# A change to a kernel

A Trainium2 kernel in raw Bass. Each change is traced through the code before it is run; then its result is given, and at the end why.

## The inputs

From the reference program:

~~~python
kernel_name = 'mk_sandwich_d1_jaxref_r8_fc14f4'
~~~

The reference program's inputs, by name, type and shape:

~~~text
L0_attn_hidden_states: float32 [2, 1024, 512]
L0_attn_w_in: float32 [1284, 512]
L0_attn_conv_w: float32 [768, 4]
L0_attn_conv_b: float32 [768]
L0_attn_A_log: float32 [4]
L0_attn_D: float32 [4]
L0_attn_dt_bias: float32 [4]
L0_attn_w_out: float32 [512, 512]
L0_attn_ln1_w: float32 [512]
L0_attn_ln2_w: float32 [512]
L0_attn_gate_w: float32 [1792, 512]
L0_attn_up_w: float32 [1792, 512]
L0_attn_down_w: float32 [512, 1792]
L0_ffn_W_res: float32 [16, 512]
L0_ffn_W_pre: float32 [4, 512]
L0_ffn_W_post: float32 [4, 512]
L0_ffn_H_res_base: float32 [4, 4]
L0_ffn_H_pre_base: float32 [4]
L0_ffn_H_post_base: float32 [4]
L0_ffn_gate: float32 [1]
L0_ffn_W_branch: float32 [128, 128]
~~~

## The kernel

This version passes the check below. Parts that the changes do not touch are left out, as marked.

~~~python
from contextlib import ExitStack
import concourse.bass as bass
from concourse import mybir
F32 = mybir.dt.float32
F32R = mybir.dt.float32r
ACT = mybir.ActivationFunctionType
ALU = mybir.AluOpType
AX = mybir.AxisListType
P = 128
D = 512
KD = D // P
H = 4
INTER = 1792
NJ = INTER // P
TOK = 2048
BATCHES = 2
TA = 256
CA = TA // P
NA = TOK // TA
TB = 512
CB = TB // P
NB = TOK // TB
# ... lines 23 to 25 left out
NPAIR = 5
# ... lines 27 to 44 left out
        self.eng, self.sem, self.per_tile, self.k, self.m = eng, sem, per_tile, 0, 0
# ... lines 46 to 56 left out
def mamba_mlp_mhc(nc, x, w_in, w_dt, conv_w, conv_b, w_out, gate_w, up_w, down_w, ln_w,
# ... lines 58 to 60 left out
    h_scr = nc.dram_tensor("h_scr", (NA, P, CA, D), F32, kind="Internal").ap()
    h2t_scr = nc.dram_tensor("h2t_scr", (NA, P, KD, TA), F32, kind="Internal").ap()
# ... lines 63 to 67 left out
    with ExitStack() as whole:
        def sem(name):
            return whole.enter_context(nc.semaphore(name))
        def sb(stack, name, shape, dt=F32):
            return stack.enter_context(nc.sbuf_tensor(name, shape, dt))
        def over_raw(stack, name, shape):
            with nc.sbuf_tensor(f"{name}_raw", shape, F32) as raw:
                pass
            return sb(stack, f"{name}_lo", shape, F32R), raw
        ident = sb(whole, "ident", [P, P])
        rows_sb = sb(whole, "rows_sb", [P, 64])
        NR = rows.shape[1]
        ln_sb = sb(whole, "ln_sb", [P, 2 * KD])
        halfc = sb(whole, "halfc", [P, CB])
        idle = sb(whole, "idle", [P, 1])
        epsc = sb(whole, "epsc", [P, CB])
        epsm = sb(whole, "epsm", [P, CB])
# ... lines 85 to 104 stand in the diff
            x_t = sb(st, "x_t", [P, 2, CA, D])
            h0 = sb(st, "h0", [P, 2, CA, D])
            u = sb(st, "u", [P, CA, D])
            u_hi = sb(st, "u_hi", [P, KD, TA], F32R)
            u_lo = sb(st, "u_lo", [P, KD, TA], F32R)
# ... lines 110 to 116 stand in the diff
            c_dec = sb(st, "c_dec", [P, 512])
            xw = sb(st, "xw", [P, 512])
            xb_tok = sb(st, "xb_tok", [P, 2 * P + H])
            state = sb(st, "state", [P, 512])
            atri = sb(st, "atri", [P, 512])
            y = sb(st, "y", [P, 512])
            h = sb(st, "h", [P, CA, D])
            h2 = sb(st, "h2", [P, CA, D])
            h2t = sb(st, "h2t", [P, KD, TA])
# ... lines 126 to 134 left out
            dt_h = sb(st, "dt_h", [H, TA])
# ... lines 136 to 146 left out
            b_tp, b_ip = banks[0:2], banks[2:4]
            b_cs, b_g, b_y, b_misc = banks[4], banks[5], banks[6], banks[7]
            DT0 = 264
            c_in = sem("constants_loaded")
# ... lines 151 to 169 left out
            ip_done = sem("in_projection_pair_done")
# ... lines 171 to 177 left out
            zs_ready = sem("z_silu_ready")
# ... lines 179 to 190 left out
            wk_ready = sem("state_weights_ready")
            g_done = sem("scores_done")
            m_ready = sem("decayed_scores_ready")
            cd_ready = sem("c_decayed_ready")
            xw_ready = sem("x_weighted_ready")
            y_done = sem("y_done")
# ... lines 197 to 202 stand in the diff
            h_ready = sem("h_ready")
            ss_ready = sem("h_mean_square_ready")
            rms_step = sem("h_rms_steps")
            h2_ready = sem("h2_ready")
            h2t_done = sem("h2_transposed")
            h2t_ready = sem("h2t_copied")
            a_out = sem("block_a_stored")
            with nc.Block() as block:
                @block.sync
                def _(sp):
                    sp.dma_start(ln_sb[:, :], ln_w).then_inc(ln_in, 16)
                    sp.dma_start(x_t[:, 0, :, :], x_a[0]).then_inc(x_in[0], 16)
                    for k in range(KD):
                        sp.dma_start(win_raw[:, k, :], w_in[:, k, :]).then_inc(win_in[k], 16)
                    sp.dma_start(rows_sb[:, 0:NR], rows.broadcast_to([P, NR])).then_inc(c_in, 16)
                    sp.dma_start(convw_sb[:, :, :], conv_w).then_inc(c_in, 16)
# ... lines 219 to 225 stand in the diff
                        sp.dma_start(x_t[:, q, :, :], at_tile(x_a, m)).then_inc(x_in[q], 16)
                    def store(m):
                        sp.wait_ge(h2_ready, m * CA + CA)
                        sp.dma_start(at_tile(h_scr, m), h[:, :, :]).then_inc(a_out, 16)
                        sp.wait_ge(h2t_ready, m * 2 + 2)
                        sp.dma_start(at_tile(h2t_scr, m), h2t[:, :, :]).then_inc(a_out, 16)
                    load_x(2, 0)
                    load_x(3, 1)
                    with sp.Fori(0, NA // 2 - 2) as b:
                        store(b * 2)
# ... lines 236 to 248 stand in the diff
                    g = nc.gpsimd
                    n = 0
                    def after(ins):
                        nonlocal n
                        n += 1
                        ins.then_inc(su_g, 1)
                        pool.wait_ge(su_g, n)
                    after(g.memset(ident[:, :], 0.0))
                    after(g.affine_select(out=ident[:, :], in_=ident[:, :], compare_op=ALU.not_equal,
                                          fill=1.0, base=0, pattern=[[-1, P]], channel_multiplier=1))
                    after(g.memset(ones[:, :], 1.0))
                    after(g.memset(negmask[:, :], 0.0))
                    after(g.affine_select(out=tri[:, :], in_=ones[:, :], compare_op=ALU.is_ge,
                                          fill=0.0, base=0, pattern=[[1, P]], channel_multiplier=-1))
                    after(g.affine_select(out=negmask[:, :], in_=negmask[:, :], compare_op=ALU.is_ge,
                                          fill=MASKED, base=0, pattern=[[1, P]], channel_multiplier=-1))
                    after(g.memset(halfc[:, :], -0.5))
                    after(g.memset(epsc[:, :], EPS))
                    after(g.memset(epsm[:, :], EPS_MHC))
                    after(g.memset(zeroc[:, :], 0.0))
                    after(g.memset(keep[:, :], 1.0))
                    for b in range(0, BATCHES + 1):
                        i = b * NA // BATCHES
                        after(g.memset(keep[:, i:i + 1], 0.0))
                    after(g.memset(state[:, :], 0.0))
# ... lines 274 to 295 left out
                    def halo(m):
                        pool.wait_ge(conv_step, m * 3 * CONV)
                        kp = keep[:, bass.ds(m, 1)].rearrange("p (a o) -> p a o", o=1)
                        g.tensor_tensor(xraw[:, :, 0:HALO], xraw[:, :, TA:TA + HALO],
# ... lines 300 to 314 left out
                    def x_weighted(m, c):
                        pool.wait_ge(wk_ready, m * CA + c + 1)
                        pool.wait_ge(xb_ready, m * CA + c + 1)
                        pool.wait_ge(st_done, m * CA + c)
                        x4 = xb_tok[:, 0:P].rearrange("p (o q) -> p o q", o=1)
# ... lines 320 to 325 stand in the diff
                        g.tensor_tensor(msq[:, :], ss[:, :], epsc[:, 0:CA], ALU.add)\
                            .then_inc(rms_step, 1)
                        pool.wait_ge(rms_step, m * 2 + 1)
                        g.tensor_tensor(rh[:, :], msq[:, :], halfc[:, 0:CA], ALU.pow).then_inc(rms_step, 1)
                    def gate_low(m):
                        pool.wait_ge(ghi, m + 1)
                        two = slice(2 * m, 2 * m + 2) if isinstance(m, int) else bass.ds(m * 2, 2)
                        g.tensor_tensor(gate_lo[:, two, :], gate_raw[:, two, :],
                                        gate_hi[:, two, :].bitcast(F32), ALU.subtract).then_inc(glo, 1)
                    def body(m, q, before, nxt, nxt2):
# ... lines 336 to 347 stand in the diff
                            a_tri(m + 1, 1 - q, 0)
                            gate_low(m)
                    ln_scales(0)
                    ln_scales(1)
                    a_tri(0, 0, 0)
                    body(0, 0, False, True, True)
                    with pool.Fori(0, NA // 2 - 2) as b:
                        body(b * 2 + 1, 1, True, True, True)
                        body(b * 2 + 2, 0, True, True, True)
# ... lines 357 to 362 stand in the diff
                    a = nc.scalar
                    act.wait_ge(ln_in, 16)
                    for k in range(KD):
                        act.wait_ge(win_in[k], 16)
                        a.activation(win_hi[:, k, :], win_raw[:, k, :], ACT.Copy,
                                     scale=ln_sb[:, k:k + 1]).then_inc(whi, 1)
                    act.wait_ge(c_in, 80)
                    for k in range(KD):
                        ins = a.activation(wdt_hi[:, k, :], wdt_raw[:, k, :], ACT.Copy,
                                           scale=ln_sb[:, k:k + 1])
# ... lines 373 to 375 left out
                    def u_high(m):
                        for i in range(2):
                            act.wait_ge(ut_done, m * 2 + i + 1)
                            if not (isinstance(m, int) and m == 0):
                                act.wait_ge(ip_done, m * NPAIR)
                            a.copy(u_hi[:, 2 * i:2 * i + 2, :],
                                   b_tp[i][:, :].rearrange("p (k q) -> p k q", k=2)).then_inc(uh_ready, 1)
                    def conv_in(m, g):
                        act.wait_ge(ip_done, m * NPAIR + g + 1)
                        act.wait_ge(halo_ready, m + 1)
                        bank = b_ip[(QOF[0] + g) % 2]
                        a.copy(xraw[:, 2 * g:2 * g + 2, HALO:HALO + TA],
                               bank[:, :].rearrange("p (k q) -> p k q", k=2)).then_inc(xraw_ready, 1)
                        for k in range(2):
                            ch = 2 * g + k
                            ins = a.activation(xbc[:, QOF[0], ch, :], bank[:, k * TA:k * TA + TA], ACT.Identity,
                                               bias=convb_sb[:, ch:ch + 1], scale=convw_sb[:, ch, TAPS - 1:TAPS])
# ... lines 393 to 400 stand in the diff
                        if not (isinstance(m, int) and m == 0):
                            act.wait_ge(dtp_done, m)
                        a.copy(dt_h[:, :], b_misc[0:H, 0:TA]).then_inc(dth_ready, 1)
                    def dt_e(m):
                        act.wait_ge(dt_step, m * DT + 2)
                        a.activation(e1[:, :], nabs[:, :], ACT.Exp).then_inc(dt_exp, 1)
                    def xbc_th(m, q, g):
# ... lines 408 to 410 left out
                        a.activation(xbc_tanh[:, g, :], xbc[:, q, 2 * g:2 * g + 2, :].rearrange("p c q -> p (c q)"),
                                     ACT.Tanh).then_inc(xtanh, 1)
                    def tok_major(m, c):
# ... lines 414 to 416 left out
                        a.copy(xb_tok[:, :], b_misc[:, 0:2 * P + H]).then_inc(xb_ready, 1)
                    def exp_cs(m, c):
                        act.wait_ge(csbc_done, m * CA + c + 1)
                        if not (isinstance(m, int) and m * CA + c == 0):
                            act.wait_ge(cd_ready, m * CA + c)
                            act.wait_ge(s_upd, m * CA + c)
                        a.activation(ecs[:, :], b_cs[:, :], ACT.Exp).then_inc(ecs_ready, 1)
                    def decays(m, c):
# ... lines 425 to 430 stand in the diff
                            act.wait_ge(h2t_done, m * 2)
                            act.wait_ge(rms_step, m * 2)
                        a.activation(h2[:, c, :], h[:, c, :], ACT.Square, scale=float(D) ** -0.5,
                                     accum_out=ss[:, c:c + 1])\
                            .then_inc(ss_ready, 1)
                    def h2t_copy(m):
                        for i in range(2):
                            act.wait_ge(h2t_done, m * 2 + i + 1)
                            if not (isinstance(m, int) and m == 0):
                                act.wait_ge(a_out, m * 32)
                            for k in range(2):
                                ins = a.activation(h2t[:, 2 * i + k, :], b_tp[i][:, k * TA:k * TA + TA],
                                                   ACT.Copy, scale=ln_sb[:, KD + 2 * i + k:KD + 2 * i + k + 1])
                            ins.then_inc(h2t_ready, 1)
                    QOF = [0]
                    def gate_high(m):
                        act.wait_ge(gate_in, 16)
                        two = slice(2 * m, 2 * m + 2) if isinstance(m, int) else bass.ds(m * 2, 2)
                        a.copy(gate_hi[:, two, :], gate_raw[:, two, :]).then_inc(ghi, 1)
# ... lines 450 to 452 left out
                    dt_e(0)
                    act.wait_ge(su_v, SU_V)
                    for g in range(3):
                        conv_in(0, g)
                    for g in range(3):
# ... lines 458 to 467 stand in the diff
                        if before:
                            square_sum(m - 1, 1)
                        if nxt:
                            dt_copy(m + 1)
                            dt_e(m + 1)
                            conv_in(m + 1, 0)
                        if before:
                            h2t_copy(m - 1)
                        if nxt:
# ... lines 477 to 482 stand in the diff
                        if nxt:
                            xbc_th(m + 1, 1 - q, 1)
                        square_sum(m, 0)
                        if nxt:
                            conv_in(m + 1, 2)
                            z_th(m + 1, 1 - q, 0)
                            xbc_th(m + 1, 1 - q, 2)
                            z_th(m + 1, 1 - q, 1)
                    body(0, 0, False, True)
                    with act.Fori(0, NA // 2 - 1) as b:
# ... lines 493 to 498 stand in the diff
                def _(dve):
                    v = nc.vector
                    n = 0
                    def after(ins):
                        nonlocal n
                        n += 1
                        ins.then_inc(su_v, 1)
                        dve.wait_ge(su_v, n)
# ... lines 507 to 517 left out
                    def ln_out(m, q):
# ... lines 519 to 521 left out
                        for t in range(CA):
                            v.tensor_scalar(h0[:, q, t, :], x_t[:, q, t, :], mom[:, t, 0:1], rstd[:, t:t + 1],
                                            ALU.subtract, ALU.mult).then_inc(h0_ready, 1)
                    def rms_out(m, q):
# ... lines 526 to 528 left out
                        for t in range(CA):
                            v.tensor_scalar(u[:, t, :], x_t[:, q, t, :], mom[:, t, 0:1], rr[:, t:t + 1],
                                            ALU.subtract, ALU.mult).then_inc(u_ready, 1)
                    def u_low(m):
                        for i in range(2):
                            dve.wait_ge(uh_ready, m * 2 + i + 1)
                            v.tensor_tensor(u_lo[:, 2 * i:2 * i + 2, :],
                                            b_tp[i][:, :].rearrange("p (k q) -> p k q", k=2),
                                            u_hi[:, 2 * i:2 * i + 2, :].bitcast(F32), ALU.subtract)\
                                .then_inc(ul_ready, 1)
                    def conv(m, q, g):
# ... lines 540 to 545 left out
                        for tap in range(TAPS - 2, -1, -1):
                            for ch in (2 * g, 2 * g + 1):
                                if tap < TAPS - 2:
                                    s.wait(1)
                                s.done(v.scalar_tensor_tensor(xbc[:, q, ch, :], xraw[:, ch, tap:tap + TA],
                                                              convw_sb[:, ch, tap:tap + 1],
                                                              xbc[:, q, ch, :], ALU.mult, ALU.add))
                    def xbc_silu(m, q, g):
                        dve.wait_ge(xtanh, m * 3 + g + 1)
                        flat = xbc[:, q, 2 * g:2 * g + 2, :].rearrange("p c q -> p (c q)")
                        v.scalar_tensor_tensor(flat, xbc_tanh[:, g, :], 1.0, flat, ALU.add, ALU.mult)\
# ... lines 557 to 564 stand in the diff
                        s.begin(m)
                        dve.wait_ge(dtp_done, m + 1)
                        b2 = rows_sb[:, H:3 * H]
                        s.done(v.tensor_tensor(pre[:, :], b_misc[:, DT0:DT0 + 2 * H], b2, ALU.add))
                        s.wait()
                        s.done(v.scalar_tensor_tensor(nabs[:, :], pre[:, :], -1.0, pre[:, :], ALU.mult, ALU.min))
# ... lines 571 to 592 left out
                    def differences(m, c):
# ... lines 594 to 597 left out
                        for hh in range(H):
                            v.scalar_tensor_tensor(decay[:, hh * P:hh * P + P], b_cs[:, hh * P:hh * P + P],
                                                   xb_tok[:, 2 * P + hh:2 * P + hh + 1], negmask[:, :],
                                                   ALU.subtract, ALU.add)
                        v.tensor_tensor(wt[:, :], heads(b_cs[:, :])[:, :, P - 1], xb_tok[:, 2 * P:2 * P + H],
                                        ALU.subtract).then_inc(diff_done, 1)
                    def decay_scores(m, q, c):
# ... lines 605 to 611 left out
                        for hh in range(H):
                            ins = v.scalar_tensor_tensor(decay[:, hh * P:hh * P + P], b_g[:, hh * P:hh * P + P],
                                                         dtv[:, q, c * H + hh:c * H + hh + 1],
                                                         decay[:, hh * P:hh * P + P], ALU.mult, ALU.mult)
                        ins.then_inc(m_ready, 1)
                    def y_gate(m, q, c):
                        dve.wait_ge(y_done, m * CA + c + 1)
                        if not (isinstance(m, int) and m * CA + c == 0):
                            dve.wait_ge(o_done, m * CA + c)
                        for hh in range(H):
                            ins = v.scalar_tensor_tensor(y[:, hh * P:hh * P + P], xbc[:, q, 0, c * P:c * P + P],
                                                         rows_sb[:, 3 * H + hh:3 * H + hh + 1],
                                                         b_y[:, hh * P:hh * P + P], ALU.mult, ALU.add)
                        ins.then_inc(yd_ready, 1)
                        dve.wait_ge(yd_ready, m * CA + c + 1)
                        v.tensor_tensor(heads(y[:, :]), heads(y[:, :]), zs[:, q, :, c * P:c * P + P], ALU.mult)\
                            .then_inc(yg_ready, 1)
                    def state_update(m, q, c):
# ... lines 630 to 632 left out
                        for hh in range(H):
                            ins = v.scalar_tensor_tensor(state[:, hh * P:hh * P + P], state[:, hh * P:hh * P + P],
                                                         ecs[:, hh * P + P - 1:hh * P + P],
                                                         b_cs[:, hh * P:hh * P + P], ALU.mult, ALU.add)
# ... lines 637 to 642 left out
                    def residual(m, q, c):
                        dve.wait_ge(o_done, m * CA + c + 1)
                        if not (isinstance(m, int) and m == 0):
                            dve.wait_ge(a_out, m * 32)
                        v.tensor_tensor(h[:, c, :], b_y[:, :], h0[:, q, c, :], ALU.add).then_inc(h_ready, 1)
# ... lines 648 to 658 left out
                    for k in range(KD):
                        dve.wait_ge(whi, k + 1)
                        v.scalar_tensor_tensor(win_lo[:, k, :], win_raw[:, k, :], ln_sb[:, k:k + 1],
                                               win_hi[:, k, :].bitcast(F32),
                                               ALU.mult, ALU.subtract).then_inc(wlo, 1)
                    u_low(0)
                    dve.wait_ge(su_a, 1)
                    for k in range(KD):
                        ins = v.scalar_tensor_tensor(wdt_lo[:, k, :], wdt_raw[:, k, :], ln_sb[:, k:k + 1],
                                                     wdt_hi[:, k, :].bitcast(F32), ALU.mult, ALU.subtract)
                    after(ins)
                    dve.wait_ge(c_in, 80)
                    dve.wait_ge(su_a, 3)
                    after(v.tensor_scalar(a_rate[:, :], a_rate[:, :], -1.0, None, ALU.mult))
# ... lines 673 to 680 stand in the diff
                    dt_chain(0, 0)
                    for g in range(3):
                        conv(0, 0, g)
                    rms_out(1, 1)
                    for g in range(3):
                        xbc_silu(0, 0, g)
                    for i in range(2):
                        z_silu(0, 0, i)
                    def body(m, q, before, nxt, nxt2):
# ... lines 690 to 695 left out
                        if before:
# ... lines 697 to 701 left out
                        if before:
# ... lines 703 to 726 left out
                    with dve.Fori(0, NA // 2 - 2) as b:
# ... lines 728 to 730 left out
                    body(NA - 3, 1, True, True, True)
                    body(NA - 2, 0, True, True, False)
                    body(NA - 1, 1, True, False, False)
                    residual(NA - 1, 1, 1)
                    h2_norm(NA - 1)
                @block.tensor
                def _(pe):
                    t_ = nc.tensor
                    def u_transpose(m):
# ... lines 740 to 744 left out
                        for i in range(2):
                            for k in range(2):
                                for t in range(CA):
                                    ins = t_.transpose(b_tp[i][:, k * TA + t * P:k * TA + t * P + P],
                                                       u[:, t, (2 * i + k) * P:(2 * i + k + 1) * P], ident[:, :])
                            ins.then_inc(ut_done, 1)
                    def in_proj(m, q, g):
                        if g < 2:
                            if not (isinstance(m, int) and m == 0):
                                pe.wait_ge(zs_ready, m * 2 - 1 + g)
                        else:
                            pe.wait_ge(tap_ready, m * 3 + g - 1)
                        bank = b_ip[(q + g) % 2]
                        for c in range(2):
# ... lines 759 to 762 left out
                            for k in range(KD):
                                for wv, uv in ((win_hi, u_hi), (win_lo, u_hi), (win_hi, u_lo)):
                                    ins = t_.matmul(bank[:, c * TA:c * TA + TA], wv[:, k, col:col + P], uv[:, k, :],
                                                    start=(n == 0), stop=(n == 3 * KD - 1))
                                    n += 1
                        ins.then_inc(ip_done, 1)
                    def dt_proj(m):
# ... lines 770 to 773 left out
                        for k in range(KD):
                            for wv, uv in ((wdt_hi, u_hi), (wdt_lo, u_hi), (wdt_hi, u_lo)):
                                ins = t_.matmul(b_misc[0:H, 0:TA], wv[:, k, :], uv[:, k, :],
# ... lines 777 to 779 left out
                    def dt_transpose(m):
                        for t in range(CA):
                            ins = t_.transpose(b_misc[:, DT0 + t * H:DT0 + t * H + H], dt_h[:, t * P:t * P + P],
                                               ident[0:H, 0:H])
                        ins.then_inc(dtp_done, 1)
                    def scan_in(m, q, c, nxt):
# ... lines 786 to 793 left out
                        t_.transpose(b_misc[:, 0:P], xbc[:, q, 0, tok], ident[:, :])
                        t_.transpose(b_misc[:, P:2 * P], xbc[:, q, 1, tok], ident[:, :])
                        t_.matmul(b_misc[:, 2 * P:2 * P + H], tri[:, :], av[:, q, c * H:c * H + H],
                                  start=True, stop=True).then_inc(misc_done, 1)
                        pe.wait_ge(atri_ready, m * CA + c + 1)
                        t_.matmul(b_cs[:, :], ones[:, :], atri[:, :], start=True, stop=True).then_inc(csbc_done, 1)
                        if not (isinstance(m, int) and m * CA + c == 0):
                            pe.wait_ge(m_ready, m * CA + c)
                        t_.matmul(b_g[:, :], xbc[:, q, 1, tok], xbc[:, q, 2:6, tok],
                                  start=True, stop=True).then_inc(g_done, 1)
                    def scan_out(m, c):
# ... lines 805 to 810 left out
                            pe.wait_ge(s_upd, m * CA + c)
                        t_.matmul(b_y[:, :], xb_tok[:, 0:P], decay[:, :], start=True, stop=False)
                        for hh in range(H):
                            ins = t_.matmul(b_y[:, hh * P:hh * P + P], state[:, hh * P:hh * P + P],
                                            c_dec[:, hh * P:hh * P + P], start=False, stop=(hh == H - 1))
                        ins.then_inc(y_done, 1)
# ... lines 817 to 826 stand in the diff
                        if isinstance(m, int) and m == NA - 1:
                            pe.wait_ge(h2t_ready, m * 2)
                        elif isinstance(m, int) and m == NA - 2:
                            pe.wait_ge(ul_ready, NA * 2)
                        else:
                            pe.wait_ge(ul_ready, m * 2 + 4)
                        for i in range(2):
                            for k in range(2):
                                for t in range(CA):
                                    ins = t_.transpose(b_tp[i][:, k * TA + t * P:k * TA + t * P + P],
# ... lines 837 to 843 left out
                    for g in range(NPAIR):
# ... lines 845 to 847 left out
                    def body(m, q, before, nxt):
# ... lines 849 to 851 left out
                        if before:
# ... lines 853 to 858 left out
                        if before:
# ... lines 860 to 870 left out
                    body(0, 0, False, True)
                    with pe.Fori(0, NA // 2 - 1) as b:
                        body(b * 2 + 1, 1, True, True)
                        body(b * 2 + 2, 0, True, True)
                    body(NA - 1, 1, True, False)
# ... lines 876 to 881 stand in the diff
            h2_hi = sb(st, "h2_hi", [P, KD, TB], F32R)
            h2_lo = sb(st, "h2_lo", [P, KD, TB], F32R)
            hm = sb(st, "hm", [P, CB, D])
            x1 = sb(st, "x1", [P, CB, D])
            xn = sb(st, "xn", [P, CB, D])
            th = sb(st, "th", [P, TB])
            glu = sb(st, "glu", [P, 2, TB])
            tr = sb(st, "tr", [P, D])
            prod = tr
            mix = sb(st, "mix", [P, CB, D])
# ... lines 892 to 963 left out
            with nc.Block() as block:
                @block.sync
                def _(sp):
                    def load_h2(m):
                        sp.wait_ge(hl_ready, m * KD)
                        for uu in range(2):
                            sp.dma_start(h2_raw[:, :, uu * TA:uu * TA + TA],
                                         at_tile(h2t_scr_b[:, uu], m)).then_inc(h2_in, 16)
                    def load_hm(m):
                        if not (isinstance(m, int) and m == 0):
                            sp.wait_ge(x1_ready, m * CB)
                        for uu in range(2):
                            sp.dma_start(hm[:, 2 * uu:2 * uu + 2, :], at_tile(h_scr_b[:, uu], m))\
                                .then_inc(hm_in, 16)
                    def load_x(m, t):
                        sp.dma_start(x1[:, t, :], at_tile(x_b[:, :, t], m)).then_inc(xb_in[t], 16)
                    def store(m, nxt):
                        for t in range(CB):
                            sp.wait_ge(fin, m * CB + t + 1)
                            sp.dma_start(at_tile(out_b[:, :, t], m), mix[:, t, :]).then_inc(b_out, 16)
                            if nxt:
                                load_x(m + 1, t)
                    def load_up(i):
                        j0, j1 = UP_LOADS[i]
                        sp.dma_start(up_raw[:, j0:j1, :], up_w[:, j0:j1, :]).then_inc(ur_in[i], 16)
                    def load_down(i):
                        j0, j1 = DOWN_LOADS[i]
                        sp.dma_start(down_sb[:, j0:j1, :], down_w[:, j0:j1, :]).then_inc(dn_in[i], 16)
# ... lines 992 to 997 left out
                    sp.dma_start(wlog[:, :, :], w_logit).then_inc(k_in, 16)
                    sp.dma_start(wbr[:, :], w_branch).then_inc(k_in, 16)
# ... lines 1000 to 1003 left out
                    with sp.Fori(1, NB - 1) as m:
                        load_hm(m)
                        load_h2(m + 1)
                        store(m - 1, True)
                    load_hm(NB - 1)
                    store(NB - 2, True)
                    store(NB - 1, False)
                    sp.wait_ge(b_out, 16 * TOK // P)
                @block.gpsimd
                def _(pool):
# ... lines 1014 to 1068 left out
                    def mix_scale(m, t):
# ... lines 1070 to 1079 left out
                        g.tensor_tensor(fs[:, t:t + 1], zeroc[:, 0:1], fs[:, t:t + 1], ALU.subtract)\
# ... lines 1081 to 1104 left out
                def _(act):
                    a = nc.scalar
                    def up_high(j):
# ... lines 1108 to 1110 left out
                        a.copy(up_hi[:, j, :], up_raw[:, j, :]).then_inc(up_h, 1)
                    a.activation(sg[:, 0:1], rows_sb[:, 16:17], ACT.Exp, scale=-1.0).then_inc(b_su, 1)
                    act.wait_ge(h2_in, 32)
                    for k in range(KD):
                        a.copy(h2_hi[:, k, :], h2_raw[:, k, :]).then_inc(hh_ready, 1)
                    up_high(0)
                    up_high(1)
                    def h2_high(m):
                        act.wait_ge(h2_in, m * 32 + 32)
                        act.wait_ge(up_done, m * NJ)
                        for k in range(KD):
                            a.copy(h2_hi[:, k, :], h2_raw[:, k, :]).then_inc(hh_ready, 1)
# ... lines 1123 to 1127 left out
                    def tr_copy(m, t):
# ... lines 1129 to 1137 left out
                        if last and t % 2:
                            a.copy(th[:, :], b_up[:, :]).then_inc(xt_ready, 1)
                        else:
                            a.copy(tr[:, :], b_tr[:, :]).then_inc(xt_ready, 1)
# ... lines 1142 to 1149 left out
                    def xpre_copy(m, t):
# ... lines 1151 to 1156 left out
                        a.copy(tr[:, 0:P], b_lg[:, 0:P]).then_inc(xpt_ready, 1)
                    def branch_share(m, t):
                        i = m * CB + t
                        act.wait_ge(br_done, i + 1)
                        for ii in range(4):
                            ins = a.activation(mix[:, t, ii * P:ii * P + P], b_lg[:, P:2 * P], ACT.Copy,
                                               scale=sm[:, t, 4 + ii:5 + ii])
                        ins.then_inc(ym_ready, 1)
                    def products(m):
                        act.wait_ge(hres_ready, m * 2 + 2)
                        for n in range(8):
# ... lines 1168 to 1170 left out
                            for ii in range(4):
                                ins = a.activation((tr, th)[n % 2][:, ii * P:ii * P + P],
                                                   xn[:, t, jj * P:jj * P + P], ACT.Copy,
                                                   scale=pm[:, t // 2, ii, t % 2, jj:jj + 1])
                            ins.then_inc(prod_ready, 1)
                    def mix_norm(m, t):
                        i = m * CB + t
                        act.wait_ge(lnf, i * 4 + 4)
                        a.activation(mix[:, t, :], mix[:, t, :], ACT.Identity, bias=fs[:, t:t + 1],
                                     scale=fr[:, t:t + 1]).then_inc(fin_n, 1)
# ... lines 1181 to 1208 left out
                def _(dve):
                    v = nc.vector
                    def up_low(j):
                        dve.wait_ge(up_h, j + 1)
                        v.tensor_tensor(up_lo[:, j, :], up_raw[:, j, :],
                                        up_hi[:, j, :].bitcast(F32), ALU.subtract).then_inc(up_l, 1)
                    for k in range(KD):
                        dve.wait_ge(hh_ready, k + 1)
                        v.tensor_tensor(h2_lo[:, k, :], h2_raw[:, k, :], h2_hi[:, k, :].bitcast(F32),
                                        ALU.subtract).then_inc(hl_ready, 1)
# ... lines 1219 to 1221 left out
                    def after(ins):
                        nonlocal n
                        n += 1
                        ins.then_inc(b_su, 1)
                        dve.wait_ge(b_su, n)
                    dve.wait_ge(b_su, 1)
                    after(v.tensor_scalar(sg[:, 1:2], sg[:, 0:1], 1.0, None, ALU.add))
                    after(v.reciprocal(sg[:, 2:3], sg[:, 1:2]))
                    after(v.tensor_scalar(sg[:, 3:4], sg[:, 2:3], -1.0, 1.0, ALU.mult, ALU.add))
                    after(v.memset(eye[:, :, :, :], 0.0))
                    for i in range(4):
                        after(v.tensor_scalar(eye[:, i, :, i], eye[:, i, :, i], sg[:, 3:4], None, ALU.add))
                    def h2_low(m):
                        for k in range(KD):
                            dve.wait_ge(hh_ready, m * KD + k + 1)
                            v.tensor_tensor(h2_lo[:, k, :], h2_raw[:, k, :], h2_hi[:, k, :].bitcast(F32),
                                            ALU.subtract).then_inc(hl_ready, 1)
# ... lines 1239 to 1265 left out
                    def norm_apply(m):
                        dve.wait_ge(lnb, m * 2 + 2)
                        for t in range(CB):
                            v.tensor_scalar(hm[:, t, :], hm[:, t, :], bm[:, t, 0:1], br[:, t:t + 1],
                                            ALU.subtract, ALU.mult).then_inc(nb_ready, 1)
# ... lines 1271 to 1278 left out
                    def streams_apply(m):
                        dve.wait_ge(lnx, m * 6 + 2)
                        for t in range(CB):
                            v.tensor_scalar(xn[:, t, :], x1[:, t, :], bm[:, t, 0:1], br[:, t:t + 1],
                                            ALU.subtract, ALU.mult).then_inc(xn_ready, 1)
                    def logits(m):
# ... lines 1285 to 1294 left out
                        v.tensor_tensor(sm4, pp, mx.broadcast_to([P, CB, 2, 4]), ALU.subtract).then_inc(sm_in, 1)
# ... lines 1296 to 1300 left out
                        both(lambda c: v.tensor_tensor(by_row(zl, c), by_row(zl, c), row_b(c), ALU.subtract))
                        both(lambda c: v.tensor_reduce(colv[:, c, :, :], by_col(zl, c), AX.X, ALU.max))
                        s.wait()
                        for c in range(2):
                            v.scalar_tensor_tensor(flat_i(pm, c), flat_i(zl, c), SHIFT, col_b(c),
                                                   ALU.add, ALU.subtract).then_inc(z_in, 1)
# ... lines 1307 to 1343 left out
                    def sink_end(m):
                        s.wait()
                        for c in range(2):
                            flat = pm[:, c, :, :, :].rearrange("p i t j -> p (i t j)")
                            v.scalar_tensor_tensor(flat, flat, sg[:, 2:3],
# ... lines 1349 to 1351 left out
                    def x_pre(m):
                        if not (isinstance(m, int) and m == 0):
                            dve.wait_ge(b_out, m * 16 * CB)
                        for t0 in range(0, CB, 2):
                            for n4 in range(4):
                                for t in (t0, t0 + 1):
# ... lines 1358 to 1362 left out
                                    ins = v.scalar_tensor_tensor(mix[:, t, 0:P], src, wgt, mix[:, t, 0:P],
# ... lines 1364 to 1452 left out
                def _(pe):
                    t_ = nc.tensor
                    def product(m, j, bank, w_hi, w_lo, signal, fresh=False, midway=None):
                        n = 0
                        for k in range(KD):
# ... lines 1458 to 1461 left out
                            for wv, hv in ((w_hi, h2_hi), (w_lo, h2_hi), (w_hi, h2_lo)):
                                ins = t_.matmul(bank[:, :], wv[:, j, k * P:k * P + P], hv[:, k, :],
# ... lines 1464 to 1478 left out
                    def down(m, j):
# ... lines 1480 to 1488 left out
                        for t in range(CB):
                            ins = t_.matmul(b_down[t][:, :], glu[:, j % 2, t * P:t * P + P], down_sb[:, j, :],
                                            start=(j == 0), stop=(j == NJ - 1))
                        ins.then_inc(down_done, 1)
                    def stream_transpose(c, t):
# ... lines 1494 to 1503 left out
                        for k in range(KD):
                            ins = t_.transpose(bank[:, k * P:k * P + P], xn[:, t, k * P:k * P + P], ident[:, :])
                        ins.then_inc(xt_done, 1)
                    def stream_logits(c, t):
# ... lines 1508 to 1514 left out
                        for k in range(KD):
                            ins = t_.matmul(b_lg[:, t * NLOG:(t + 1) * NLOG], src[:, k * P:k * P + P],
                                            wlog[:, k, :], start=(k == 0), stop=(k == KD - 1))
                        ins.then_inc(lg_done, 1)
                    def branch_transpose(c, t):
# ... lines 1520 to 1523 left out
                        t_.transpose(b_lg[:, 0:P], mix[:, t, 0:P], ident[:, :]).then_inc(xpt_done, 1)
                    def branch(c, t):
                        pe.wait_ge(xpt_ready, c * CB + t + 1)
                        t_.matmul(b_lg[:, P:2 * P], tr[:, 0:P], wbr[:, :], start=True, stop=True)\
# ... lines 1528 to 1563 left out
def kernel(**inputs):
# ... lines 1565 to 1572 left out
    z, xb, dt = w_in[:, :D], w_in[:, D:D + 6 * P], w_in[:, D + 6 * P:]
    def by_hidden(w):
        return w.reshape(NJ, P, KD, P).transpose(3, 0, 2, 1).reshape(P, NJ, KD * P)
    feeds = {
        "x": i["L0_attn_hidden_states"].reshape(TOK, D),
# ... lines 1578 to 1581 left out
        "w_out": by_chunk(i["L0_attn_w_out"].T),
# ... lines 1583 to 1598 left out
    args.append(nc.dram_tensor("out_0", (TOK, D), F32, kind="ExternalOutput").ap())
    mamba_mlp_mhc(nc, *args)
    r = _run(nc, [arrays], core_ids=[0])
    return r.results[0]["out_0"].reshape(BATCHES, TOK // BATCHES, D)
~~~

## The check

Each version is built for the chip and then run in the instruction-level simulator with its race detector on. The run must end, and the outputs must be finite and agree with the reference within bounds. A version can fail by a data race, a semaphore race, a deadlock, NaN or inf, wrong values, a read of memory that it has not written, or a refusal by the build. The simulator fills memory that was never written with NaN and refuses most reads of bytes that still belong to an earlier tile.

## Change 1, to the kernel above

~~~diff
--- before.py
+++ after.py
@@ -85,20 +85,24 @@
         zeroc = sb(whole, "zeroc", [P, 1])
         gate_hi = sb(whole, "gate_hi", [P, NJ, KD * P], F32R)
         gate_lo, gate_raw = over_raw(whole, "gate", [P, NJ, KD * P])
-        h2_raw = sb(whole, "h2_raw", [P, KD, TB])
         h2_in = sem("h2t_loaded")
         banks = [whole.enter_context(nc.psum_tensor(f"bank{i}", [P, 512], F32)) for i in range(8)]
         with ExitStack() as st:
+            with nc.sbuf_tensor("h2_raw", [P, KD, TB], F32) as h2_raw:
+                pass
+            win_hi = sb(st, "win_hi", [P, KD, 2 * NPAIR * P], F32R)
             tri = sb(st, "tri", [P, P])
             negmask = sb(st, "negmask", [P, P])
             ones = sb(st, "ones", [P, P])
             keep = sb(st, "keep", [P, NA + 1])
-            win_hi = sb(st, "win_hi", [P, KD, 2 * NPAIR * P], F32R)
             win_lo, win_raw = over_raw(st, "win", [P, KD, 2 * NPAIR * P])
             wdt_raw = sb(st, "wdt_raw", [P, KD, H])
             wdt_hi = sb(st, "wdt_hi", [P, KD, H], F32R)
             wdt_lo = sb(st, "wdt_lo", [P, KD, H], F32R)
-            wout_sb = sb(st, "wout_sb", [P, H, D])
+            wout_hi = sb(st, "wout_hi", [P, H, D], F32R)
+            wout_lo, wout_raw = over_raw(st, "wout", [P, H, D])
+            y_hi = sb(st, "y_hi", [P, D], F32R)
+            y_lo = sb(st, "y_lo", [P, D], F32R)
             convw_sb = sb(st, "convw_sb", [P, NXBC, TAPS])
             convb_sb = sb(st, "convb_sb", [P, NXBC])
             a_rate = sb(st, "a_rate", [P, 2 * H])
@@ -110,7 +114,6 @@
             xraw = sb(st, "xraw", [P, NXBC, HALO + TA])
             xbc = sb(st, "xbc", [P, 2, NXBC, TA])
             xbc_tanh = sb(st, "xbc_tanh", [P, 3, 2 * TA])
-            z_tanh = sb(st, "z_tanh", [P, 2, 2 * TA])
             zs = sb(st, "zs", [P, 2, H, TA])
             decay = sb(st, "decay", [P, 512])
             ecs = sb(st, "ecs", [P, 512])
@@ -197,6 +200,10 @@
             st_done = sem("chunk_state_done")
             yd_ready = sem("y_plus_dx_ready")
             yg_ready = sem("y_gated_ready")
+            yh_ready = sem("y_hi_ready")
+            yl_ready = sem("y_lo_ready")
+            wo_hi = sem("w_out_hi_ready")
+            wo_lo = sem("w_out_lo_ready")
             s_upd = sem("state_updated")
             state_raw = sem("state_before_reset")
             o_done = sem("out_projection_done")
@@ -219,7 +226,7 @@
                     sp.dma_start(convb_sb[:, :], conv_b).then_inc(c_in, 16)
                     sp.dma_start(wdt_raw[:, :, :], w_dt).then_inc(c_in, 16)
                     sp.dma_start(x_t[:, 1, :, :], x_a[1]).then_inc(x_in[1], 16)
-                    sp.dma_start(wout_sb[:, :, :], w_out).then_inc(c_in, 16)
+                    sp.dma_start(wout_raw[:, :, :], w_out).then_inc(c_in, 16)
                     sp.dma_start(gate_raw[:, :, :], gate_w).then_inc(gate_in, 16)
                     def load_x(m, q):
                         sp.wait_ge(h0_ready, (m - 2) * CA + CA)
@@ -236,13 +243,14 @@
                         load_x(b * 2 + 4, 0)
                         store(b * 2 + 1)
                         load_x(b * 2 + 5, 1)
-                    store(NA - 4)
-                    sp.wait_ge(a_out, 32 * (NA - 3))
+                    for m in range(NA - 4, NA - 1):
+                        store(m)
+                    sp.wait_ge(a_out, 32 * (NA - 1))
+                    sp.wait_ge(ip_done, NA * NPAIR)
                     for uu in range(2):
                         sp.dma_start(h2_raw[:, :, uu * TA:uu * TA + TA],
                                      h2t_scr_b[0, uu]).then_inc(h2_in, 16)
-                    for m in range(NA - 3, NA):
-                        store(m)
+                    store(NA - 1)
                     sp.wait_ge(a_out, 32 * NA)
                 @block.gpsimd
                 def _(pool):
@@ -320,6 +328,10 @@
                         w4 = wk[:, :].rearrange("p (h o) -> p h o", o=1)
                         g.tensor_tensor(heads(xw[:, :]), x4.broadcast_to([P, H, P]),
                                         w4.broadcast_to([P, H, P]), ALU.mult).then_inc(xw_ready, 1)
+                    def y_low(m, c):
+                        pool.wait_ge(yh_ready, m * CA + c + 1)
+                        g.tensor_tensor(y_lo[:, :], y[:, :], y_hi[:, :].bitcast(F32), ALU.subtract)\
+                            .then_inc(yl_ready, 1)
                     def h_rms(m):
                         pool.wait_ge(ss_ready, m * CA + CA)
                         pool.wait_ge(h2_ready, m * CA)
@@ -336,12 +348,19 @@
                         if nxt:
                             halo(m + 1)
                         c_decayed(m, q, 0)
+                        if before:
+                            y_low(m - 1, 1)
                         x_weighted(m, 0)
                         if before:
                             h_rms(m - 1)
                         if nxt2:
                             ln_scales(m + 2)
                         a_tri(m, q, 1)
+                        if isinstance(m, int) and m == 0:
+                            pool.wait_ge(wo_hi, 1)
+                            g.tensor_tensor(wout_lo[:, :, :], wout_raw[:, :, :], wout_hi[:, :, :].bitcast(F32),
+                                            ALU.subtract).then_inc(wo_lo, 1)
+                        y_low(m, 0)
                         c_decayed(m, q, 1)
                         x_weighted(m, 1)
                         if nxt:
@@ -357,6 +376,7 @@
                     body(NA - 3, 1, True, True, True)
                     body(NA - 2, 0, True, True, False)
                     body(NA - 1, 1, True, False, False)
+                    y_low(NA - 1, 1)
                     h_rms(NA - 1)
                 @block.scalar
                 def _(act):
@@ -393,8 +413,8 @@
                         ins.then_inc(tap_ready, 1)
                     def z_th(m, q, i):
                         act.wait_ge(ip_done, m * NPAIR + 3 + i + 1)
-                        act.wait_ge(zs_ready, m * 2 + i - 1) if not (isinstance(m, int) and m == 0 and i < 1 + 1) else None
-                        a.activation(z_tanh[:, i, :], b_ip[(q + 3 + i) % 2][:, :], ACT.Tanh, scale=0.5)\
+                        a.activation(zs[:, q, 2 * i:2 * i + 2, :].rearrange("p c q -> p (c q)"),
+                                     b_ip[(q + 3 + i) % 2][:, :], ACT.Tanh, scale=0.5)\
                             .then_inc(ztanh, 1)
                     def dt_copy(m):
                         act.wait_ge(dth_done, m + 1)
@@ -425,6 +445,11 @@
                         act.wait_ge(diff_done, m * CA + c + 1)
                         a.activation(wt[:, :], wt[:, :], ACT.Exp).then_inc(e_ready, 1)
                         a.activation(decay[:, :], decay[:, :], ACT.Exp).then_inc(e_ready, 1)
+                    def y_high(m, c):
+                        act.wait_ge(yg_ready, m * CA + c + 1)
+                        if not (isinstance(m, int) and m * CA + c == 0):
+                            act.wait_ge(o_done, m * CA + c)
+                        a.copy(y_hi[:, :], y[:, :]).then_inc(yh_ready, 1)
                     def square_sum(m, c):
                         act.wait_ge(h_ready, m * CA + c + 1)
                         if not (isinstance(m, int) and m == 0):
@@ -458,10 +483,13 @@
                         xbc_th(0, 0, g)
                     for i in range(2):
                         z_th(0, 0, i)
+                    a.copy(wout_hi[:, :, :], wout_raw[:, :, :]).then_inc(wo_hi, 1)
                     def body(m, q, before, nxt):
                         QOF[0] = 1 - q
                         tok_major(m, 0)
                         exp_cs(m, 0)
+                        if before:
+                            y_high(m - 1, 1)
                         decays(m, 0)
                         if nxt:
                             u_high(m + 1)
@@ -477,6 +505,7 @@
                             gate_high(m)
                             conv_in(m + 1, 1)
                             xbc_th(m + 1, 1 - q, 0)
+                        y_high(m, 0)
                         tok_major(m, 1)
                         exp_cs(m, 1)
                         decays(m, 1)
@@ -493,6 +522,7 @@
                         body(b * 2 + 1, 1, True, True)
                         body(b * 2 + 2, 0, True, True)
                     body(NA - 1, 1, True, False)
+                    y_high(NA - 1, 1)
                     square_sum(NA - 1, 1)
                     h2t_copy(NA - 1)
                 @block.vector
@@ -557,8 +587,8 @@
                             .then_inc(xbc_ready, 1)
                     def z_silu(m, q, i):
                         dve.wait_ge(ztanh, m * 2 + i + 1)
-                        v.scalar_tensor_tensor(zs[:, q, 2 * i:2 * i + 2, :].rearrange("p c q -> p (c q)"),
-                                               z_tanh[:, i, :], 1.0, b_ip[(q + 3 + i) % 2][:, :],
+                        flat = zs[:, q, 2 * i:2 * i + 2, :].rearrange("p c q -> p (c q)")
+                        v.scalar_tensor_tensor(flat, flat, 1.0, b_ip[(q + 3 + i) % 2][:, :],
                                                ALU.add, ALU.mult).then_inc(zs_ready, 1)
                     def dt_chain(m, q):
                         s = Steps(dve, dt_step, DT)
@@ -673,8 +703,8 @@
                     after(v.tensor_scalar(convw_sb[:, :, :].rearrange("p c t -> p (c t)"),
                                           convw_sb[:, :, :].rearrange("p c t -> p (c t)"), 0.5, None, ALU.mult))
                     after(v.tensor_scalar(convb_sb[:, :], convb_sb[:, :], 0.5, None, ALU.mult))
-                    after(v.tensor_scalar(wout_sb[:, :, :].rearrange("p h d -> p (h d)"),
-                                          wout_sb[:, :, :].rearrange("p h d -> p (h d)"), 0.5, None, ALU.mult))
+                    after(v.tensor_scalar(wout_raw[:, :, :].rearrange("p h d -> p (h d)"),
+                                          wout_raw[:, :, :].rearrange("p h d -> p (h d)"), 0.5, None, ALU.mult))
                     assert n == SU_V
                     ln_stats(1, 1)
                     ln_moments(1)
@@ -817,10 +847,15 @@
                         t_.matmul(b_cs[:, :], xb_tok[:, P:2 * P], xw[:, :], start=True, stop=True)\
                             .then_inc(st_done, 1)
                     def out_proj(m, c):
-                        pe.wait_ge(yg_ready, m * CA + c + 1)
+                        if isinstance(m, int) and m * CA + c == 0:
+                            pe.wait_ge(wo_lo, 1)
+                        pe.wait_ge(yl_ready, m * CA + c + 1)
+                        n = 0
                         for hh in range(H):
-                            ins = t_.matmul(b_y[:, :], y[:, hh * P:hh * P + P], wout_sb[:, hh, :],
-                                            start=(hh == 0), stop=(hh == H - 1))
+                            for yv, wv in ((y_hi, wout_hi), (y_hi, wout_lo), (y_lo, wout_hi)):
+                                ins = t_.matmul(b_y[:, :], yv[:, hh * P:hh * P + P], wv[:, hh, :],
+                                                start=(n == 0), stop=(n == 3 * H - 1))
+                                n += 1
                         ins.then_inc(o_done, 1)
                     def h2_transpose(m):
                         pe.wait_ge(h2_ready, m * CA + CA)
@@ -876,6 +911,7 @@
                     out_proj(NA - 1, 1)
                     h2_transpose(NA - 1)
         with ExitStack() as st:
+            sb(st, "h2_raw_place", [P, KD, TB])
             up_hi = sb(st, "up_hi", [P, NJ, KD * P], F32R)
             up_lo, up_raw = over_raw(st, "up", [P, NJ, KD * P])
             down_sb = sb(st, "down_sb", [P, NJ, D])
~~~

### Trace

1. The hunks, in order.
 - Allocation: `h2_raw` leaves `whole`. It is opened and closed at the head of the first `st`, and `win_hi` follows it there.
 - `wout_sb` becomes `wout_hi` plus the overlay `wout_lo`/`wout_raw`. `y_hi` and `y_lo` are added, and `z_tanh` is dropped.
 - Semaphores `yh_ready`, `yl_ready`, `wo_hi`, `wo_lo` are added.
 - SP: the weight load goes to `wout_raw`. The first `h2_raw` load moves after store(NA-2) and a wait on `ip_done`.
 - Pool: `y_low` and the one-time `wout_lo` subtraction.
 - ACT: `z_th` writes `zs` and loses a wait. `y_high` and the `wout_hi` copy are new.
 - DVE: `z_silu` works in place, and the 0.5 scaling goes to `wout_raw`.
 - PE: `out_proj` runs 12 float32r matmuls into `b_y`.
 - Second phase: `h2_raw_place` is placed first.

2. Space, per partition. The `whole` stack loses `[P, KD, TB]`, which is 4·512·4 = 8192 bytes. The first phase gains `wout_hi` 8192, `y_hi` 2048 and `y_lo` 2048, and loses `z_tanh` 2·512·4 = 4096. The overlay pair costs what `wout_sb` did. The net is -8192 + 8192 + 4096 - 4096 = 0. The second phase is -8192 + 8192 = 0. No growth.

3. Where does `h2_raw` lie? It is freed before `win_hi` is allocated, so `win_hi` (4·1280·4 = 20480 bytes) starts at the same address and covers all 8192 bytes. This is the idiom of `over_raw`. In the second phase `sb(st, "h2_raw_place", [P, KD, TB])` is the first allocation from the same base, so the address stays reserved there while the old handle is used. No second-phase tensor can land on it.

4. Can the DMA into `h2_raw` overwrite live `win_hi`? SP does `sp.wait_ge(ip_done, NA * NPAIR)`, with NA = 2048/256 = 8, so the threshold is 40. `in_proj` increments once per (m, g), 5 per m, so 40 means the last projection of m = 7 has finished. Its matmuls are the PE readers of `win_hi`. The DVE reads of `win_hi` produce `win_lo`, an operand of those same matmuls; the PE wait for it lies in lines left out. ACT writes `win_hi` before either. `dt_proj` reads `wdt_hi`, another buffer. No reader of `win_hi` remains.

5. Are the DRAM bytes there? SP stores m = 4, 5, 6 and waits `a_out` ≥ 32·7 = 224. Up to there SP has issued exactly 7 stores of two DMAs at 16 each, so 224 means all have landed, chunks 0 and 1 included. No later DMA can fill the count, since store(7) is issued afterwards. The Trainium skill says only the full increment shows that a DMA's data has landed, and this threshold is the full sum. SP then stores m = 7 and waits 256. The second phase's ACT waits `h2_in` ≥ 32, two loads of 16. Ordered.

6. Can SP stall? The loop covers store(0) to store(3) and the range 4 to 6 follows, so m = 0..7 are each stored once. `ip_done` = 40 does not depend on store(7): projections of m = 7 precede the last PE body. ACT's `h2t_copy(7)` waits `a_out` ≥ 224, already issued. No cycle here.

7. `z_th` writes `zs[:, q]` from ACT. Does an old reader still hold it? In ACT body m, `z_th(m+1, 1-q, i)` overwrites the slot last read by `y_gate(m-1, 1-q, 1)`. Earlier in the same body, `y_high(m - 1, 1)` waits `yg_ready` ≥ (m-1)·2 + 2, and that count comes from the `tensor_tensor` that reads `zs`. At m = 1, `z_th(2, 0, ·)` follows `yg_ready` ≥ 2, which covers both chunks of m = 0. At m = 6, `z_th(7, 1, ·)` follows `yg_ready` ≥ 12, chunks of m = 5. At m = 0 slot 1 is fresh. Closed by the `y_high` wait.

8. The write-after-write with `z_silu(m-1)` also needs an order. PE's `in_proj(m+1, ·, 0)` waits `zs_ready` ≥ 2m+1, beyond the 2m increments of z_silu(0..m-1), and `z_th(m+1)` waits on `ip_done` from it. The removed wait guarded only `z_tanh`. `z_silu` waits `ztanh` ≥ 2m+i+1 and reads and writes the same elements with one PSUM input, with the same pattern for input and output. No offset overlap.

9. The `wout` chain. The DMA raises `c_in`; five loads make 80, and DVE waits 80 before scaling. The scaling goes through `after`, inside SU_V. ACT has `act.wait_ge(su_v, SU_V)` before `conv_in(0, g)`, hence before `a.copy(wout_hi...)`. Pool waits `wo_hi` ≥ 1 and subtracts in place over `wout_raw`, after ACT's read has finished. PE waits `wo_lo` ≥ 1 in `out_proj(0, 0)`, where m is an int. Both names are written before being read.

10. The `y` chain, with i = m·2+c. `y_high` waits `yg_ready` ≥ i+1 and `o_done` ≥ i, so the previous matmuls no longer read `y_hi`. `y_low` waits `yh_ready` ≥ i+1, which carries `o_done` ≥ i and so guards `y_lo`. `out_proj` waits `yl_ready` ≥ i+1. `y_gate` of i+1 waits `o_done` ≥ i+1, so neither ACT nor Pool still reads `y`. For i = 0, 1, 7 and 15 the counts match: one increment per chunk on each semaphore, with tails `y_high(NA - 1, 1)` and `y_low(NA - 1, 1)` giving 16.

11. `b_y`: `out_proj` overwrites what `y_gate` reads. `yl_ready` reaches back through `yh_ready` to `yg_ready`, and `y_gate` waits its own `yd_ready` first. The bank is free of DVE. The group is 12 matmuls, `start` at n = 0 and `stop` at n = 11, over [128, 512] fp32, one bank.

12. Operand legality: Pool touches `y`, `y_hi`, `y_lo` and the weights, all SBUF. Both matmul operands are F32R of [P, P] and [P, 512], written as F32R by ACT or Pool, as `gate_lo` is. The dropped low·low term is tiny.

13. Does the new order close a cycle? ACT's `y_high(m-1, 1)` follows `exp_cs(m, 0)`, and Pool's `y_low(m-1, 1)` follows `c_decayed(m, q, 0)`. So PE must issue the csbc matmul of `scan_in(m, q, 0)` before `out_proj(m-1, 1)`. The PE body's lines are left out. ACT's `y_high(m, 0)` precedes `tok_major(m, 1)`, so DVE must reach `y_gate(m, 0)` without chunk 1. Pool's `y_low(m, 0)` follows `ln_scales(m+2)` and `h_rms(m-1)`; the latter needs `square_sum(m-1, 1)`, which ACT issues before `y_high(m, 0)`. The DVE body is also left out. Nothing printed forms a loop: for m = 0, `wo_hi` is raised before ACT's body and Pool's wait is met.

14. Weighing. No printed line yields a race, a missing writer, a lack of space or a wrong number. The riskiest new access is ACT's write into `zs`, closed by `act.wait_ge(yg_ready, m * CA + c + 1)` in the preceding `y_high`. The next is the DMA over `win_hi`, closed by the `ip_done` wait of 40. The remaining doubt is a slot cycle through the omitted PE and DVE bodies. The forecast is a pass.

Verdict before the run: it passes the check (chance of passing: 80 in 100).

### Result

The version passed the check.

## Why change 1 passed

A near version read memory that it had not written, or went out of bounds:

~~~text
RuntimeError: Attempt to read data for sbuf tensor h2_raw (id: 77) accessed memory that's potentially conflicting with
  - h2_early (line 91, 
~~~

From that version to this one:

~~~diff
--- before.py
+++ after.py
@@ -89,5 +89,5 @@
         banks = [whole.enter_context(nc.psum_tensor(f"bank{i}", [P, 512], F32)) for i in range(8)]
         with ExitStack() as st:
-            with nc.sbuf_tensor("h2_early", [P, KD, TB], F32) as h2_early:
+            with nc.sbuf_tensor("h2_raw", [P, KD, TB], F32) as h2_raw:
                 pass
             win_hi = sb(st, "win_hi", [P, KD, 2 * NPAIR * P], F32R)
@@ -249,5 +249,5 @@
                     sp.wait_ge(ip_done, NA * NPAIR)
                     for uu in range(2):
-                        sp.dma_start(h2_early[:, :, uu * TA:uu * TA + TA],
+                        sp.dma_start(h2_raw[:, :, uu * TA:uu * TA + TA],
                                      h2t_scr_b[0, uu]).then_inc(h2_in, 16)
                     store(NA - 1)
@@ -912,5 +912,5 @@
                     h2_transpose(NA - 1)
         with ExitStack() as st:
-            h2_raw = sb(st, "h2_raw", [P, KD, TB])
+            sb(st, "h2_raw_place", [P, KD, TB])
             up_hi = sb(st, "up_hi", [P, NJ, KD * P], F32R)
             up_lo, up_raw = over_raw(st, "up", [P, NJ, KD * P])
~~~

The easiest place to break was the early load of `h2_raw`: the DMA writes in the first phase and the compute engines read in the second, across two allocation scopes. Two of the things that keep it right are these. `sp.wait_ge(ip_done, NA * NPAIR)` holds the DMA until 8·5 = 40 projection groups have finished with `win_hi`, which lies over the same bytes. The handle `h2_raw`, opened and closed before `win_hi`, is the only name used for those bytes by the writer and by every reader, while `sb(st, "h2_raw_place", [P, KD, TB])` only reserves the space in the second phase.

The near version shows what the single name prevents. There the DMA wrote through `h2_early` and the second phase read through a new `h2_raw` at what was likely the same address. The message refuses the read because the bytes still belong to `h2_early`. The data had been loaded, but under another tensor. The deciding rule comes from the check's text and the message: the simulator refuses most reads, through one tensor, of bytes that still belong to another, earlier one. Changing three lines, the two that name `h2_early` at its allocation and in the `dma_start`, and the one that made a second `h2_raw`, removed the refusal.

The trace in hindsight. The forecast was right. Step 3 decided it: the address stays reserved "while the old handle is used", with step 4 adding the count of 40 for `ip_done`. Step 3 described the placeholder as protection against other second-phase tensors; it did not say that a second real name for the loaded bytes would be refused, which is what the near version shows. Recounted: space nets to 0 in both phases, `a_out` 224 and 256, `ip_done` 40, `y` semaphores 16. Steps 4 and 13 leaned on left-out PE and DVE lines; the pass settles the doubt of step 13 about a cycle in the simulator only. A run on a chip: not run.

To carry over. When a load is moved ahead of a scope change onto reused SBUF bytes, check that writer and readers go through one tensor name, that the new scope reserves the same place, and that a wait covers the last reader of the old contents.
